# A change to a kernel

A Trainium2 kernel in raw Bass. Each change is traced through the code before it is run; then its result is given, and at the end why.

## The inputs

From the reference program:

~~~python
kernel_name = 'mk_seq_postln_d1_jaxref_r8_9871b7'
_drawn_inputs = setup_inputs
def setup_inputs(seed: int=0):
    np.random.seed(seed)
    _w = jnp.asarray
    def _L0_attn_setup():
        import jax, jax.numpy as jnp
        import numpy as np
        N_LAYER = 12
        N_HEAD = 16
        N_EMBD = 128
        key = jax.random.key(seed)
        k0, k1, k2 = jax.random.split(key, 3)
        B, T, C = (4, 256, N_EMBD)
        inputs_embeds = jax.random.normal(k0, (B, T, C), dtype=jnp.float32)
        Wqkv = jax.random.normal(k1, (N_LAYER, 3 * C, C), dtype=jnp.float32) * 0.0002
        bqkv = jnp.zeros((N_LAYER, 3 * C), dtype=jnp.float32)
        Wproj = jax.random.normal(k2, (N_LAYER, C, C), dtype=jnp.float32) * 0.0002
        bproj = jnp.zeros((N_LAYER, C), dtype=jnp.float32)
        return {'inputs_embeds': inputs_embeds, 'Wqkv': Wqkv, 'bqkv': bqkv, 'Wproj': Wproj, 'bproj': bproj}
    _L0_attn_in = _L0_attn_setup()
    def _L0_ffn_setup():
        import jax, jax.numpy as jnp
        import numpy as np
        DIM = 128
        HIDDEN = 384
        SCALE = 1.0 / 127.0
        def _dequant(w_int, dtype):
            return w_int.astype(dtype) * jnp.asarray(SCALE, dtype)
        key = jax.random.key(seed)
        k_x, k_g, k_u, k_d = jax.random.split(key, 4)
        x = jax.random.normal(k_x, (4, 256, DIM), dtype=jnp.float32)
        w_gate = jax.random.randint(k_g, (HIDDEN, DIM), -127, 128, dtype=jnp.int32)
        w_up = jax.random.randint(k_u, (HIDDEN, DIM), -127, 128, dtype=jnp.int32)
        w_down = jax.random.randint(k_d, (DIM, HIDDEN), -127, 128, dtype=jnp.int32)
        return {'x': x, 'w_gate': w_gate, 'w_up': w_up, 'w_down': w_down}
    _L0_ffn_in = _L0_ffn_setup()
    _d = {'L0_attn_inputs_embeds': _L0_attn_in['inputs_embeds'], 'L0_attn_Wqkv': _L0_attn_in['Wqkv'], 'L0_attn_bqkv': _L0_attn_in['bqkv'], 'L0_attn_Wproj': _L0_attn_in['Wproj'], 'L0_attn_bproj': _L0_attn_in['bproj'], 'L0_ffn_w_gate': _L0_ffn_in['w_gate'], 'L0_ffn_w_up': _L0_ffn_in['w_up'], 'L0_ffn_w_down': _L0_ffn_in['w_down']}
    _x0 = _d['L0_attn_inputs_embeds']
    _d['L0_attn_inputs_embeds'] = jax.random.normal(jax.random.fold_in(jax.random.key(seed), 1), (16, 256, 128), dtype=_x0.dtype)
    del _x0
    return _d
def setup_inputs(seed=0):
    import zlib
    import numpy as np
    out = dict(_drawn_inputs(seed))
    spreads = {'L0_attn_bqkv': (0.0, 0.8), 'L0_attn_bproj': (0.0, 0.1)}
    factors = {'L0_attn_Wqkv': 8.0, 'L0_attn_Wproj': 8.0}
    for name, (base, spread) in spreads.items():
        noise = np.random.default_rng([zlib.crc32(name.encode()), seed]).standard_normal(out[name].shape)
        drawn = base * np.exp(spread * noise) if base else spread * noise
        out[name] = jnp.asarray(drawn.astype(out[name].dtype))
    for name, factor in factors.items():
        out[name] = (out[name] * factor).astype(out[name].dtype)
    return out
~~~

## The kernel

This version passes the check below. Parts that the changes do not touch are left out, as marked.

~~~python
from contextlib import ExitStack
import numpy as np
import concourse.bass as bass
from concourse import mybir
F32 = mybir.dt.float32
F32R = mybir.dt.float32r
I32 = mybir.dt.int32
ALU = mybir.AluOpType
ACT = mybir.ActivationFunctionType
AX_X = mybir.AxisListType.X
P = 128
LAYERS = 12
BATCHES = 16
# ... lines 14 to 16 left out
QUAD = 32
QUADS = P // QUAD
GROUPS = 4
GB = BATCHES // GROUPS
PAIRS = BATCHES // 2
HIDDEN = 384
HC = HIDDEN // P
TILES = BATCHES * T // P
CT = 4
CHUNKS = TILES // CT
EPS = 1e-5
# ... lines 28 to 36 stand in the diff
WQ, WK, WV, WP = 0, QUADS * P, (QUADS + 1) * P, (QUADS + 2) * P
BQ = (QUADS + 3) * P
BK, BV, BP = BQ + QUAD, BQ + QUAD + P, BQ + QUAD + 2 * P
WCOLS = BP + 1
C_ID, C_PROJ, C_BLK, C_HOT = 0, P, 2 * P, 2 * P + QUAD
# ... lines 42 to 45 left out
S_H, S_B, S_MU, SCOLS = 0, P, 2 * P, 2 * P + 2
def build(nc, x_tok, x_chan, weights, ffn_weights, consts, out):
    x_v = x_tok.rearrange("p (t c) -> p t c", t=TILES)
    out_v = out.rearrange("(n t p) c -> n p t c", p=P, t=CT)
    with ExitStack() as ctx:
        def sb(name, shape, dt=F32):
            return ctx.enter_context(nc.sbuf_tensor(name, shape, dt))
        def sem(name):
            return ctx.enter_context(nc.semaphore(name))
        ps = ctx.enter_context(nc.psum_tensor("ps", [P, 8, 512], F32))
        WARM_BANK = 7
        HALF_BANKS = (slice(0, 4), slice(4, 8))
        GK_BANKS = (2, 3, 0, 1)
        ROWS_BANK = 6
# ... lines 60 to 66 stand in the diff
        NUB_BANKS = (0, 1, 2, 3)
        Z_FIRST_BANKS = (3, 0)
        Z_BANK, HT_BANK, DOWN_BANK = 4, 5, 6
        GATE_BANKS, UP_BANKS = (0, 2, 7), (1, 3, 0)
        cst = sb("cst", [P, CCOLS])
        ident = cst[:, C_ID:C_ID + P]
        project = cst[:, C_PROJ:C_PROJ + P]
        blk = cst[:, C_BLK:C_BLK + QUAD]
# ... lines 75 to 78 left out
        xchan = sb("xchan", [P, BATCHES * T])
        gram_raw = sb("gram_raw", [P, BATCHES, P + 1])
        gram = sb("gram", [P, BATCHES, P])
        state_hi = sb("state_hi", [P, BATCHES, SCOLS], F32R)
# ... lines 83 to 90 stand in the diff
        step_hi_f = step_hi[:].bitcast(F32)
        s_rows = sb("s_rows", [P, QUADS, 2 * P])
        s_quad_hi = sb("s_quad_hi", [P, 2 * P], F32R)
        s_quad_lo = sb("s_quad_lo", [P, 2 * P], F32R)
        s_hi = sb("s_hi", [P, QUADS, 2 * P], F32R)
        s_lo = sb("s_lo", [P, QUADS, 2 * P], F32R)
        wq_hi = sb("wq_hi", [P, QUADS * P], F32R)
        wq_lo = sb("wq_lo", [P, QUADS * P], F32R)
        gk = sb("gk", [P, BATCHES, P])
        mt = sb("mt", [P, BATCHES, QUAD])
        a_cent = sb("a_cent", [P, BATCHES, P])
        bqp = sb("bqp", [P, BATCHES, QUAD])
        mbq = sb("mbq", [P, BATCHES])
        rows = sb("rows", [P, 2 * P])
        kdiag = sb("kdiag", [P, GB, P])
        shift = sb("shift", [P, BATCHES, 2])
        means = sb("means", [P, GROUPS * QUAD])
        means_by_group = means[:, :].rearrange("p (g r) -> p g r", r=QUAD)[:, :, 0:2 * GB].rearrange("p g (k b) -> p g k b", k=2)
        mu0 = sb("mu0", [P, BATCHES])
        neg_mu0 = sb("neg_mu0", [P, BATCHES])
# ... lines 111 to 123 left out
        wp_cent = sb("wp_cent", [P, P])
        nu_part = sb("nu_part", [P, GROUPS * QUAD])
        nu_part_own = sb("nu_part_own", [P, GB, P])
        nu_means = sb("nu_means", [P, GROUPS * QUAD])
# ... lines 128 to 145 left out
        bsum = gram_raw[:, :, 0:P]
# ... lines 147 to 153 left out
        x_in = [sem(f"x_in{i}") for i in range(PAIRS)]
# ... lines 155 to 175 left out
        gram_ready = sem("gram_ready")
        mu_ready = sem("mu_ready")
        mu_hi_set = sem("mu_hi_set")
        mu_split = sem("mu_split")
# ... lines 180 to 184 left out
        m_ready = sem("m_ready")
# ... lines 186 to 191 left out
        wq_lo_ready = sem("wq_lo_ready")
        s_low_half_ready = sem("s_low_half_ready")
        s_high_half_ready = sem("s_high_half_ready")
        s_quad_hi_ready = sem("s_quad_hi_ready")
        s_quad_lo_ready = sem("s_quad_lo_ready")
        s_hi_ready = sem("s_hi_ready")
        s_lo_ready = sem("s_lo_ready")
        n_done = sem("n_done")
        step_ready = sem("step_ready")
        step_hi_ready = sem("step_hi_ready")
        step_lo_ready = sem("step_lo_ready")
# ... lines 203 to 211 stand in the diff
        bsum_ready = sem("bsum_ready")
        wp_chain = sem("wp_chain")
        nu_part_ready = sem("nu_part_ready")
# ... lines 215 to 249 left out
        def group(tile, g):
            return tile[:, GB * g:GB * (g + 1), :]
        def loop(eng, count):
            return nc.Fori(0, count, engines=(eng.engine,), hint_back_edge=True)
# ... lines 254 to 267 stand in the diff
            return ps[:, k, P * (b % GB):P * (b % GB + 1)]
        def mu_column(b):
            return means[:, QUAD * (b // GB) + b % GB:QUAD * (b // GB) + b % GB + 1]
        def nu_column(b):
            return nu_part[:, QUAD * (b // GB) + b % GB:QUAD * (b // GB) + b % GB + 1]
        def twice(tile):
            return tile[:, :].rearrange("p (g r) -> p g r", r=QUAD)[:, :, 0:2 * GB].rearrange("p g (k b) -> p g k b", k=2)
        def z_bank(n, t):
            return Z_FIRST_BANKS[t // 2] if isinstance(n, int) and n == 0 else Z_BANK
        def by_group(part):
            return part.rearrange("p (g b) k -> p g k b", b=GB)
        def s_banks(h):
# ... lines 280 to 285 stand in the diff
        scaled = (slice(0, CT // 2), slice(CT // 2, CT - 1))
        def down_half(h):
            return ps[:, (DOWN_BANK, HT_BANK)[h], :].rearrange("p (t c) -> p t c", t=CT)[:, halves[h], :]
        @block.sync
        def _(sp):
            per = TILES // PAIRS
            sp.dma_start(xt[:, x_first[0], :], x_v[:, x_first[0], :]).then_inc(x_in[0], 16)
            for i in range(1, PAIRS, 2):
                sp.dma_start(xt[:, per * i:per * (i + 1), :], x_v[:, per * i:per * (i + 1), :]).then_inc(x_in[i], 16)
            sp.dma_start(w[:, 0, :], weights[0]).then_inc(w_in[0], 16)
            sp.dma_start(cst[:, :], consts).then_inc(cst_in, 16)
            for i in range(2, PAIRS, 2):
                sp.wait_ge(x_in[i], 16)
# ... lines 299 to 305 stand in the diff
                    cols = slice(CT * P * k, CT * P * (k + 1))
                    sp.dma_start(xchan[:, cols], x_chan[:, cols]).then_inc(xchan_in[k], 16)
                if k == LOW_LAYER:
                    sp.wait_ge(low_most_ready, 1)
                    sp.dma_start(low_row[0:1, :], low_most[:, 0:1]).then_inc(low_row_in, 16)
            for c in range(CHUNKS - 1):
                sp.wait_ge(o_ready, c + 2)
                sp.dma_start(out_v[bass.ds(c, 1), :, :, :].rearrange("a p t c -> (a p) t c"),
                             o[:, bass.ds(c * (CT * P), CT * P)].rearrange("p (t c) -> p t c", t=CT)).then_inc(out_done, 16)
            for h in range(2):
                sp.wait_ge(o_ready, CHUNKS + 1 + h)
                sp.dma_start(out_v[CHUNKS - 1][:, scaled[h], :], o_last[:, scaled[h], :]).then_inc(out_done, 16)
            sp.wait_ge(out_done, 16 * (CHUNKS + 2))
        @block.gpsimd
        def _(pool):
            nc.gpsimd.memset(shift[:, :, :], 0.0).then_inc(zeros_set, 1)
# ... lines 322 to 328 stand in the diff
                nc.gpsimd.tensor_tensor(
                    xc[:, slot, :].rearrange("p (b t) -> p b t", b=2),
                    xchan[:, bass.ds(c * (CT * P), CT * P)].rearrange("p (b t) -> p b t", b=2),
                    neg_mu0[:, bass.ds(c * 2, 2)].unsqueeze(2).to_broadcast([P, 2, T]), ALU.add).then_inc(xc_ready, 1)
            def layer(s, at, last, first):
                def low_of_wq():
                    pool.wait_ge(wq_hi_ready, at(1, 1))
                    nc.gpsimd.tensor_tensor(wq_lo[:, :], w[:, s, WQ:WQ + QUADS * P], wq_hi[:, :].bitcast(F32),
                                            ALU.subtract).then_inc(wq_lo_ready, 1)
                def split_quad():
                    pool.wait_ge(s_high_half_ready, at(1, 1))
                    nc.gpsimd.tensor_copy(s_quad_hi[:, :], s_rows[:, QUADS - 1, :]).then_inc(s_quad_hi_ready, 1)
                    pool.wait_ge(s_quad_hi_ready, at(1, 1))
# ... lines 342 to 349 stand in the diff
                    nc.gpsimd.tensor_tensor(bqp[:, :, :], mt[:, :, :],
# ... lines 351 to 357 stand in the diff
                    bq_products()
                    split_quad()
                    for g in range(1, GROUPS):
                        sum_of_b(g)
                    return
                low_of_wq()
                split_quad()
# ... lines 365 to 371 stand in the diff
                    nc.gpsimd.tensor_tensor(wgu_lo[:, :], fw[:, 0:2 * HIDDEN], wgu_hi[:, :].bitcast(F32),
                                            ALU.subtract).then_inc(ffn_w_ready, 1)
                if at(1, 0) == CENTRE_LAYER - 1:
                    pool.wait_ge(cst_in, 16)
                    nc.gpsimd.tensor_copy(own_spread[:, :], own_rows.to_broadcast([P, P])).then_inc(own_spread_ready, 1)
# ... lines 377 to 386 left out
            def norm2(n):
                rstd(n, var2, var2_ready, rstd2, rstd2_ready)
                pool.wait_ge(rstd2_ready, n + 1)
                nc.gpsimd.tensor_tensor(
                    o[:, bass.ds(n * (CT * P), CT * P)].rearrange("p (t c) -> p t c", t=CT), y[:, :, :],
                    rstd2[:, :].unsqueeze(2).to_broadcast([P, CT, P]), ALU.mult).then_inc(o_ready, 1)
# ... lines 393 to 420 left out
        def _(act):
            per = TILES // PAIRS
            act.dma_start(xt[:, x_first[1], :], x_v[:, x_first[1], :]).then_inc(x_in[0], 16)
            for i in range(2, PAIRS, 2):
                act.dma_start(xt[:, per * i:per * (i + 1), :], x_v[:, per * i:per * (i + 1), :]).then_inc(x_in[i], 16)
            nc.scalar.activation(silu_first[:, :], zeros[:, 0:1], ACT.Silu)
            for pair in range(PAIRS):
                act.wait_ge(gram_done, pair + 1)
                nc.scalar.mul(gram_raw[:, 2 * pair:2 * pair + 2, :],
                              ps[:, pair, 0:2 * (P + 1)].rearrange("p (b c) -> p b c", b=2), 1.0 / T).then_inc(gram_copied, 1)
            def layer(s, at, last, first):
                for g in range(GROUPS):
                    act.wait_ge(gk_done, at(GROUPS, g + 1))
# ... lines 434 to 449 stand in the diff
                    act.wait_ge(fw_in, 16)
                    nc.scalar.copy(fw[:, 0:2 * HIDDEN], fw_int[:, 0:2 * HIDDEN]).then_inc(ffn_chain, 1)
                if at(1, 0) == FW_LAYER + 1:
                    act.wait_ge(ffn_chain, 1)
                    nc.scalar.copy(wgu_hi[:, :], fw[:, 0:2 * HIDDEN]).then_inc(ffn_chain, 1)
# ... lines 455 to 467 stand in the diff
                h_high(0)
                step_high(3)
                h_high(1)
                h_high(2)
                h_high(3)
                for e in range(PAIRS):
# ... lines 474 to 481 stand in the diff
                    act.wait_ge(nub_done, 2)
                    nc.scalar.copy(nu_b[:, 2:GB, :], products(NUB_BANKS[0])[:, 2:GB, :]).then_inc(nub_ready, 1)
                else:
                    nc.scalar.copy(group(nu_b, g), products(NUB_BANKS[g])).then_inc(nub_ready, 1)
# ... lines 486 to 494 left out
            def ht_copy(n):
                act.wait_ge(ht_done, n + 1)
                nc.scalar.copy(ht_hi[:, :], ps[:, HT_BANK, :]).then_inc(ht_hi_ready, 1)
            def gate(n, j):
                act.wait_ge(gate_done, n * HC + (j + 1))
                nc.scalar.activation(sg[:, j, :], ps[:, GATE_BANKS[j], :], ACT.Silu, scale=SCALE_W).then_inc(silu_ready, 1)
# ... lines 501 to 512 left out
            nc.scalar.copy(nu_b[:, 0:2, :], products(NUB_FIRST_BANK)[:, 0:2, :]).then_inc(nub_ready, 1)
            act.wait_ge(nu_part_done, 1)
            for b in range(GB):
                nc.scalar.activation(nu_part_own[:, b, :], ps[:, NU_PART_BANK, 0:P], ACT.Copy, scale=one_hot[:, b:b + 1])\
# ... lines 517 to 527 left out
            act.dma_start(out_v[CHUNKS - 1][:, t, :], o_last[:, t, :]).then_inc(out_done, 16)
        @block.vector
# ... lines 530 to 536 stand in the diff
            nc.vector.tensor_copy(means_by_group, gram_raw[:, :, P].rearrange("p (g b) -> p g b", b=GB).unsqueeze(2)
                                  .to_broadcast([P, GROUPS, 2, GB])).then_inc(mu_ready, PAIRS)
            nc.vector.tensor_copy(mu0[:, :], gram_raw[:, :, P]).then_inc(means_ready, 1)
# ... lines 540 to 546 stand in the diff
                                        project.unsqueeze(1).to_broadcast([P, GB, P]), ALU.add).then_inc(a_ready, 1)
            def nu_columns():
                dve.wait_ge(shift_ready, LAYERS)
                nc.vector.tensor_tensor(twice(nu_part), shift[:, :, 0].rearrange("p (g b) -> p g b", b=GB).unsqueeze(2)
                                        .to_broadcast([P, GROUPS, 2, GB]),
                                        mu0[:, :].rearrange("p (g b) -> p g b", b=GB).unsqueeze(2)
                                        .to_broadcast([P, GROUPS, 2, GB]), ALU.add).then_inc(nu_part_ready, 1)
            def layer(s, at, last, first):
                dve.wait_ge(w_in[s], at(8, 16 - 8 * s))
                dve.wait_ge(mean_done, at(1, 1))
                nc.vector.tensor_tensor(rows[:, :], ps[:, ROWS_BANK, 0:2 * P], w[:, s, BK:BK + 2 * P],
                                        ALU.add).then_inc(rows_ready, 1)
                dve.wait_ge(rows_ready, at(1, 1))
                nc.vector.tensor_tensor(kdiag[:, :, :], rows[:, 0:P].unsqueeze(1).to_broadcast([P, GB, P]),
                                        one_hot.unsqueeze(2).to_broadcast([P, GB, P]), ALU.mult).then_inc(kdiag_ready, 1)
# ... lines 562 to 566 left out
                if at(1, 0) == FW_LAYER + 3:
                    dve.wait_ge(wd_meaned, 1)
                    nc.vector.tensor_tensor(wd, wd, wd_mean[:, :].unsqueeze(2).to_broadcast([P, HC, P]),
                                            ALU.subtract).then_inc(ffn_w_ready, 1)
# ... lines 571 to 579 left out
                if at(1, 0) == LAYERS - 2:
                    dve.wait_ge(w_in[1 - s], 16 * LAYERS // 2)
                    nc.vector.tensor_reduce(wp_mean[:, :], w[:, 1 - s, WP:WP + P], AX_X, ALU.add).then_inc(wp_chain, 1)
# ... lines 583 to 585 left out
                    nc.vector.tensor_scalar(wp_cent[:, :], w[:, 1 - s, WP:WP + P], wp_mean[:, :], None,
                                            ALU.subtract).then_inc(wp_chain, 1)
                if last:
                    nc.vector.tensor_copy(twice(nu_means), means_by_group[:, :, 0:1, :].to_broadcast([P, GROUPS, 2, GB]))\
                        .then_inc(nu_means_ready, 1)
                if not last:
                    nc.vector.tensor_copy(by_group(state_hi[:, :, S_MU:SCOLS]), means_by_group).then_inc(mu_hi_set, 1)
# ... lines 593 to 600 stand in the diff
                                            blk.unsqueeze(1).to_broadcast([P, GB, QUAD]), ALU.mult).then_inc(m_ready, 1)
                def take_s():
# ... lines 603 to 625 stand in the diff
                    dve.wait_ge(bqp_ready, at(1, 1))
                    nc.vector.tensor_reduce(mbq[:, :], bqp[:, :, :], AX_X, ALU.add).then_inc(mbq_ready, 1)
# ... lines 628 to 636 left out
                def take_shift():
                    dve.wait_ge(shift_done, at(1, 1))
                    nc.vector.tensor_scalar(shift[:, :, 0], ps[:, SHIFT_BANK, 0:BATCHES], w[:, s, BP:BP + 1], None,
# ... lines 640 to 646 left out
                    return
                for g in range(GROUPS):
# ... lines 649 to 672 stand in the diff
            every_layer(layer)
            def z_part(c, n, slot):
                dve.wait_ge(z_done, n + 1)
                nc.vector.tensor_tensor(
                    z[:, slot].rearrange("p (b t) c -> p b t c", b=2),
                    ps[:, Z_BANK, :].rearrange("p (b t c) -> p b t c", b=2, t=2),
                    nu_b[:, bass.ds(c * 2, 2), :].unsqueeze(2).to_broadcast([P, 2, 2, P]), ALU.add).then_inc(z_ready, 1)
# ... lines 680 to 687 left out
            def ht_part(n):
                dve.wait_ge(ht_hi_ready, n + 1)
                nc.vector.tensor_tensor(ht_lo[:, :], ps[:, HT_BANK, :], ht_hi[:, :].bitcast(F32),
                                        ALU.subtract).then_inc(ht_lo_ready, 1)
            def hid_part(n, j):
                dve.wait_ge(silu_ready, n * HC + (j + 1))
                dve.wait_ge(up_done, n * HC + (j + 1))
                nc.vector.scalar_tensor_tensor(hid[:, j, :], ps[:, UP_BANKS[j], :], SCALE_W, sg[:, j, :],
                                               ALU.mult, ALU.mult).then_inc(hid_ready, 1)
            def y_part(n, slot):
                dve.wait_ge(down_done, n + 1)
                dve.wait_ge(o_ready, n + 1)
                nc.vector.tensor_tensor(y[:, :, :], ps[:, DOWN_BANK, :].rearrange("p (t c) -> p t c", t=CT), h1[:, slot],
# ... lines 701 to 715 left out
            for b, done, ready in ((0, z_half_done, z_half_ready), (1, z_done, z_ready)):
                two = range(2 * b, 2 * b + 2)
                dve.wait_ge(done, 1)
                nc.vector.tensor_tensor(
                    z[:, 0, 2 * b:2 * b + 2, :], ps[:, Z_FIRST_BANKS[b], 2 * P * b:2 * P * (b + 1)].rearrange("p (t c) -> p t c", t=2),
                    nu_b[:, b:b + 1, :].to_broadcast([P, 2, P]), ALU.add).then_inc(ready, 1)
# ... lines 722 to 746 left out
            last_slot, parts = 1, [range(CT)[part] for part in halves]
# ... lines 748 to 757 left out
            for h in range(2):
                dve.wait_ge(rstd2_ready, CHUNKS + h)
                part = scaled[h]
                nc.vector.tensor_tensor(
                    o_last[:, part, :], y[:, part, :],
                    rstd2[:, part].unsqueeze(2).to_broadcast([P, part.stop - part.start, P]), ALU.mult).then_inc(o_ready, 1)
        @block.tensor
        def _(pe):
            def three_pass(dst, l_hi, l_lo, r_hi, r_lo):
                nc.tensor.matmul(dst, l_hi, r_hi, start=True, stop=False)
                nc.tensor.matmul(dst, l_hi, r_lo, start=False, stop=False)
                return nc.tensor.matmul(dst, l_lo, r_hi, start=False, stop=True)
            def keep_warm(count):
                for _ in range(count):
                    nc.tensor.matmul(ps[:, WARM_BANK, 0:P], zeros, zeros, start=True, stop=True)
            keep_warm(WARM_START)
            for pair in range(PAIRS):
                pe.wait_ge(x_in[pair], 16 if pair else 32)
                for k in range(2):
                    for part in range(2):
                        t = 2 * (2 * pair + k) + part
                        last = nc.tensor.matmul(ps[:, pair, k * (P + 1):(k + 1) * (P + 1)], xt[:, t, 0:P], xt[:, t, :],
                                                start=part == 0, stop=part == 1)
                last.then_inc(gram_done, 1)
            def shift_stage(s, n):
                pe.wait_ge(mbq_ready, n)
                nc.tensor.matmul(ps[:, SHIFT_BANK, 0:BATCHES], w[:, s, WP:WP + P], mbq[:, :], start=True, stop=True)\
# ... lines 785 to 789 left out
            def layer(s, at, last_layer, first):
                def gk_stage(g, pairs=(0, 1)):
                    if first:
                        pe.wait_ge(gram_copied, max(2 * g + 2, GK_BANKS[g] + 1))
# ... lines 794 to 800 stand in the diff
                    if 1 in pairs:
                        last.then_inc(gk_done, 1)
                def m_means():
                    for i in range(GROUPS):
                        for q in range(QUADS):
                            own, r = slice(QUAD * i, QUAD * (i + 1)), slice(QUAD * q, QUAD * (q + 1))
                            nc.tensor.matmul(ps[r, M_BANKS[i], 0:P], rows[own, P + QUAD * q:P + QUAD * (q + 1)],
                                             kdiag[own, :, r], start=True, stop=False)
                def m_tokens(g):
                    pe.wait_ge(gk_ready, at(GROUPS, g + 1))
                    for q in range(QUADS):
                        r = slice(QUAD * q, QUAD * (q + 1))
                        last = nc.tensor.matmul(ps[r, M_BANKS[g], 0:P], w[:, s, WV + QUAD * q:WV + QUAD * (q + 1)],
                                                gk[:, GB * g:GB * (g + 1), r], start=False, stop=True)
                    last.then_inc(m_done, 1)
                def rows_stage():
                    pe.wait_ge(mu_ready, at(PAIRS, PAIRS))
# ... lines 818 to 860 stand in the diff
                rows_stage()
# ... lines 862 to 913 stand in the diff
            every_layer(layer)
# ... lines 915 to 922 stand in the diff
                    nc.tensor.matmul(one_product(NUB_FIRST_BANK, b), mu_column(b).to_broadcast([P, P]), step[:, b, :],
                                     start=b == 0, stop=False)
                pe.wait_ge(nu_part_ready, 1)
                for b in range(2):
                    last = nc.tensor.matmul(one_product(NUB_FIRST_BANK, b), nu_column(b).to_broadcast([P, P]), project,
                                            start=False, stop=b == 1)
                last.then_inc(nub_done, 1)
            def nu_part_rows():
                nc.tensor.matmul(ps[:, NU_PART_BANK, 0:P], nu_part[:, :], project, start=True, stop=True).then_inc(nu_part_done, 1)
            def nu_rows():
                for g in range(GROUPS):
                    r = slice(QUAD * g, QUAD * (g + 1))
                    last = nc.tensor.matmul(ps[r, NU_ROWS_BANK, :].rearrange("p (b c) -> p b c", b=GB), nu_means[:, r],
                                            group(step, g), start=True, stop=True)
                last.then_inc(nu_rows_done, 1)
            def nub_stage():
                pe.wait_ge(own_spread_ready, 1)
                pe.wait_ge(nu_split_ready, 1)
                for g in range(GROUPS):
                    r = slice(QUAD * g, QUAD * (g + 1))
                    last = nc.tensor.matmul(products(NUB_BANKS[g]), own_spread[r, :], nu_split[r, :, :], start=True, stop=True)
                last.then_inc(nub_done, 1)
            def z_stage(c, n, slot, tokens=range(CT)):
                pe.wait_ge(xc_ready, n + 1)
                for t in tokens:
                    last = nc.tensor.matmul(
                        ps[:, z_bank(n, t), P * t:P * (t + 1)], xc[:, slot, P * t:P * (t + 1)],
# ... lines 950 to 954 left out
            def ht_stage(n, slot):
                for t in range(CT):
                    pe.wait_ge(h1_ready, n * CT + (t + 1))
                    last = nc.tensor.transpose(ps[:, HT_BANK, P * t:P * (t + 1)], h1[:, slot, t, :], ident)
# ... lines 959 to 995 left out
            pe.wait_ge(step_ready, GROUPS * (LAYERS - 1) + 2)
# ... lines 997 to 1002 left out
            pe.wait_ge(step_ready, GROUPS * LAYERS)
# ... lines 1004 to 1040 left out
            with nc.Else():
                chunks(True)
def lay_out(x, wqkv, bqkv, wproj, bproj, w_gate, w_up, w_down):
# ... lines 1044 to 1050 stand in the diff
    wts[:, :, BQ:BQ + QUAD] = 0
    for h in range(HEADS):
        rows, col = slice(HEAD * h, HEAD * (h + 1)), BQ + HEAD * (h % (QUAD // HEAD))
        wts[:, rows, col:col + HEAD] = bqkv[:, None, rows]
    wts[:, :, BK:BP] = 0
    for g in range(GROUPS):
        wts[:, QUAD * g:QUAD * g + GB, BK:BP] = bqkv[:, None, P:]
    wts[:, :, BP] = bproj
    ffn = np.concatenate([w_gate.T, w_up.T, w_down.T.reshape(HC, P, P).transpose(1, 0, 2).reshape(P, HIDDEN)], axis=1)
    cst = np.zeros((P, CCOLS), f)
    cst[:, C_ID:C_ID + P] = np.eye(P)
    cst[:, C_PROJ:C_PROJ + P] = np.eye(P) - 1.0 / P
    head = np.arange(P) // HEAD
    block = head[:, None] == (np.arange(P)[:, None] // QUAD * QUAD + np.arange(QUAD)) // HEAD
    cst[:, C_BLK:C_BLK + QUAD] = block * f(T * SCALE_ATT)
    for b in range(GB):
        cst[b::QUAD, C_HOT + b] = 1.0
        cst[GB + b::QUAD, C_HOT + b] = -1.0
    cst[:, C_ONE] = 1.0
    for b in range(GB):
        cst[b::QUAD, C_OWN] = 1.0
        cst[GB + b::QUAD, C_OWN] = -1.0
        cst[GB + b::QUAD, C_LOW] = -1.0
    flat = x.reshape(BATCHES * T, P)
    x_tok = np.ones((P, TILES, P + 1), f)
    x_tok[:, :, 0:P] = flat.reshape(TILES, P, P).transpose(1, 0, 2)
    return {
        "x_tok": x_tok.reshape(P, TILES * (P + 1)),
        "x_chan": np.ascontiguousarray(flat.T),
        "weights": wts,
        "ffn_weights": np.ascontiguousarray(ffn),
        "consts": cst,
    }
def kernel(L0_attn_inputs_embeds, L0_attn_Wqkv, L0_attn_bqkv, L0_attn_Wproj, L0_attn_bproj,
# ... lines 1085 to 1087 left out
    arrays = lay_out(*(np.asarray(a) for a in (
# ... lines 1089 to 1096 left out
~~~

## The check

Each version is built for the chip and then run in the instruction-level simulator with its race detector on. The run must end, and the outputs must be finite and agree with the reference within bounds. A version can fail by a data race, a semaphore race, a deadlock, NaN or inf, wrong values, a read of memory that it has not written, or a refusal by the build. The simulator fills memory that was never written with NaN and refuses most reads of bytes that still belong to an earlier tile. The race detector takes semaphore waits and drains, with what follows from them, as order. Queue order serves between TensorE's matmuls and transposes, except in the row-tile case below; on another engine it does not order a compute instruction's write after an earlier compute instruction's read, whatever the distance. It also counts as data races, when nothing orders them, two engines on one PSUM bank and 32-partition quadrant, reads included; two matmuls from different row tiles of one tiling mode into one bank and quadrant; and two Pool instructions in which different Q7 cores both read or both write the same 16 partitions, the cores being counted from each operand's start partition. A wait on an engine's compute instruction covers its earlier compute instructions. Most reads of SBUF or PSUM bytes last written under another tensor's name are refused, padding included.

## Change 1, to the kernel above

~~~diff
--- before.py
+++ after.py
@@ -28,9 +28,6 @@
 WARM_START = 7
 FW_LAYER = 1
 LOW_LAYER = 5
-WHOLE = 2
-SPLIT = BATCHES - WHOLE
-SPLIT_PAIRS = PAIRS - 1
 CENTRE_LAYER = 4
 SCALE_ATT = float(np.float32(1.0) / np.sqrt(np.float32(HEAD)))
 SCALE_W = float(np.float32(1.0 / 127.0))
@@ -60,7 +57,6 @@
         M_BANKS = (6, 7, 4, 5)
         H_BANKS = (0, 1, 4, 5)
         SHIFT_BANK = 3
-        B_WHOLE_BANKS = (6, 7)
         PAIR_BANKS = (slice(2, 4), slice(6, 8), slice(0, 2), slice(4, 6))
         A_BANKS = (0, 1, 7, 6)
         NUB_FIRST_BANK, NU_ROWS_BANK, NU_PART_BANK = 2, 6, 1
@@ -83,8 +79,6 @@
         state_lo = sb("state_lo", [P, BATCHES, SCOLS], F32R)
         state_hi_f = state_hi[:].bitcast(F32)
         state_lo_f = state_lo[:].bitcast(F32)
-        state_whole = sb("state_whole", [P, WHOLE, P + 2])
-        b_whole = sb("b_whole", [P, WHOLE, P])
         step = sb("step", [P, BATCHES, P])
         step_hi = sb("step_hi", [P, BATCHES, P], F32R)
         step_lo = sb("step_lo", [P, BATCHES, P], F32R)
@@ -203,9 +197,6 @@
         h_done = sem("h_done")
         h_hi_ready = sem("h_hi_ready")
         h_lo_ready = sem("h_lo_ready")
-        h_whole_ready = sem("h_whole_ready")
-        b_whole_done = sem("b_whole_done")
-        b_whole_ready = sem("b_whole_ready")
         u_done = sem("u_done")
         b_hi_ready = sem("b_hi_ready")
         b_lo_ready = sem("b_lo_ready")
@@ -254,14 +245,6 @@
         def every_layer(layer):
             for k in range(LAYERS):
                 layer(k % 2, lambda per, count, k=k: per * k + count, k == LAYERS - 1, k == 0)
-        def b_whole_out(b):
-            return ps[:, B_WHOLE_BANKS[b], 2 * P:3 * P]
-        def step_part(tile, q, split=False):
-            two = tile[:, 2 * GB * (q // 2):2 * GB * (q // 2 + 1), :].rearrange("p (g k) c -> p g k c", k=QUADS)[
-                :, :, 2 * (q % 2):2 * (q % 2) + 2, :]
-            return two[:, 0:1] if split and q == GROUPS - 1 else two
-        def split_group(tile, g):
-            return tile[:, GB * g:min(GB * (g + 1), SPLIT), :]
         def products(k):
             return ps[:, k, :].rearrange("p (b c) -> p b c", b=GB)
         def one_product(k, b):
@@ -280,6 +263,8 @@
             return ps[:, HALF_BANKS[h], 0:2 * P]
         def n_banks(h):
             return ps[:, HALF_BANKS[h], 2 * P:4 * P]
+        def n_bank(h, k):
+            return ps[:, HALF_BANKS[h].start + k, 2 * P:4 * P]
         def pair_banks(e):
             return PAIR_BANKS[e % len(PAIR_BANKS)]
         halves = (slice(0, CT // 2), slice(CT // 2, CT))
@@ -299,7 +284,7 @@
             sp.dma_start(w[:, 1, :], weights[1]).then_inc(w_in[1], 16)
             sp.dma_start(fw_int[:, :], ffn_weights).then_inc(fw_in, 16)
             for k in range(LAYERS - 2):
-                sp.wait_ge(n_done, 2 * k + 2)
+                sp.wait_ge(n_done, GROUPS * (k + 1))
                 sp.wait_ge(shift_ready, k + 1)
                 sp.dma_start(w[:, k % 2, :], weights[k + 2]).then_inc(w_in[k % 2], 16)
                 if k < CHUNKS:
@@ -322,7 +307,7 @@
             nc.gpsimd.memset(means[:, :], 0.0).then_inc(zeros_set, 1)
             nc.gpsimd.memset(nu_part[:, :], 0.0).then_inc(zeros_set, 1)
             nc.gpsimd.memset(nu_means[:, :], 0.0).then_inc(zeros_set, 1)
-            nc.gpsimd.memset(state_lo_f[:, :, S_B:SCOLS], 0.0).then_inc(b_lo_ready, SPLIT_PAIRS)
+            nc.gpsimd.memset(state_lo_f[:, :, S_B:SCOLS], 0.0).then_inc(b_lo_ready, PAIRS)
             nc.gpsimd.memset(minus_half[:, :], -0.5).then_inc(o_ready, 1)
             def centre(c, slot):
                 pool.wait_ge(xchan_in[c], 16)
@@ -342,8 +327,8 @@
                     nc.gpsimd.tensor_tensor(s_quad_lo[:, :], s_rows[:, QUADS - 1, :], s_quad_hi[:, :].bitcast(F32),
                                             ALU.subtract).then_inc(s_quad_lo_ready, 1)
                 def sum_of_b(g):
-                    nc.gpsimd.tensor_tensor(split_group(bsum, g), split_group(state_hi_f, g)[:, :, S_B:S_B + P],
-                                            split_group(state_lo_f, g)[:, :, S_B:S_B + P],
+                    nc.gpsimd.tensor_tensor(group(bsum, g), group(state_hi_f, g)[:, :, S_B:S_B + P],
+                                            group(state_lo_f, g)[:, :, S_B:S_B + P],
                                             ALU.add).then_inc(bsum_ready, 1)
                 def bq_products():
                     pool.wait_ge(m_ready, at(GROUPS, GROUPS))
@@ -351,7 +336,7 @@
                                             w[:, s, BQ:BQ + QUAD].unsqueeze(1).to_broadcast([P, BATCHES, QUAD]),
                                             ALU.mult).then_inc(bqp_ready, 1)
                 if last:
-                    pool.wait_ge(b_lo_ready, at(SPLIT_PAIRS, SPLIT_PAIRS))
+                    pool.wait_ge(b_lo_ready, at(PAIRS, PAIRS))
                     pool.wait_ge(kdiag_ready, at(1, 1))
                     sum_of_b(0)
                     low_of_wq()
@@ -365,7 +350,7 @@
                 bq_products()
                 for g in range(GROUPS):
                     pool.wait_ge(step_hi_ready, at(GROUPS, g + 1))
-                    nc.gpsimd.tensor_tensor(step_part(step_lo, g, True), step_part(step, g, True), step_part(step_hi_f, g, True),
+                    nc.gpsimd.tensor_tensor(group(step_lo, g), group(step, g), group(step_hi_f, g),
                                             ALU.subtract).then_inc(step_lo_ready, 1)
                 if at(1, 0) == FW_LAYER + 1:
                     pool.wait_ge(ffn_chain, 2)
@@ -434,16 +419,14 @@
                     nc.scalar.copy(group(gk, g), products(GK_BANKS[g])).then_inc(gk_ready, 1)
                 act.wait_ge(w_in[s], at(8, 16 - 8 * s))
                 if not first:
-                    act.wait_ge(n_done, at(2, 0))
+                    act.wait_ge(n_done, at(GROUPS, 0))
                 nc.scalar.copy(wq_hi[:, :], w[:, s, WQ:WQ + QUADS * P]).then_inc(wq_hi_ready, 1)
                 act.wait_ge(s_done, at(2, 1))
-                nc.scalar.copy(s_rows[:, 0:2, :], s_banks(0)[:, 0:2, :]).then_inc(s_low_half_ready, 1)
+                for i in range(2):
+                    nc.scalar.copy(s_rows[:, i, :], s_banks(0)[:, i, :]).then_inc(s_low_half_ready, 1)
                 act.wait_ge(s_done, at(2, 2))
-                nc.scalar.copy(s_hi[:, 0:2, :], s_banks(1)[:, 0:2, :]).then_inc(s_hi_ready, 1)
-                for b in range(WHOLE):
-                    if not first:
-                        act.wait_ge(b_whole_ready, at(WHOLE, b + 1))
-                    nc.scalar.copy(s_hi[:, 2 + b, :], s_banks(1)[:, 2 + b, :]).then_inc(s_hi_ready, 1)
+                for i in range(0, QUADS, 2):
+                    nc.scalar.copy(s_hi[:, i:i + 2, :], s_banks(1)[:, i:i + 2, :]).then_inc(s_hi_ready, 1)
                 if last:
                     return
                 if at(1, 0) == FW_LAYER:
@@ -455,13 +438,10 @@
                     nc.scalar.mul(fw[:, 2 * HIDDEN:], fw_int[:, 2 * HIDDEN:], SCALE_W).then_inc(wd_scaled, 1)
                 def step_high(g):
                     act.wait_ge(step_ready, at(GROUPS, g + 1))
-                    nc.scalar.copy(step_part(step_hi, g, True), step_part(step, g, True)).then_inc(step_hi_ready, 1)
+                    nc.scalar.copy(group(step_hi, g), group(step, g)).then_inc(step_hi_ready, 1)
                 def h_high(g):
                     act.wait_ge(h_done, at(GROUPS, g + 1))
-                    split = split_group(state_hi, g)[:, :, S_H:S_H + P]
-                    if split.shape[1] < GB:
-                        nc.scalar.copy(state_whole[:, :, 0:P], products(H_BANKS[g])[:, GB - WHOLE:, :]).then_inc(h_whole_ready, 1)
-                    nc.scalar.copy(split, products(H_BANKS[g])[:, 0:split.shape[1], :]).then_inc(h_hi_ready, 1)
+                    nc.scalar.copy(group(state_hi, g)[:, :, S_H:S_H + P], products(H_BANKS[g])).then_inc(h_hi_ready, 1)
                 step_high(0)
                 step_high(1)
                 step_high(2)
@@ -474,8 +454,7 @@
                     two = pair_banks(e)
                     act.wait_ge(u_done, at(PAIRS, e + 1))
                     nc.scalar.copy(gram[:, 2 * e:2 * e + 2, :], ps[:, two, 0:P]).then_inc(gram_ready, 1)
-                    if e < SPLIT_PAIRS:
-                        nc.scalar.copy(state_hi[:, 2 * e:2 * e + 2, S_B:S_B + P], ps[:, two, P:2 * P]).then_inc(b_hi_ready, 1)
+                    nc.scalar.copy(state_hi[:, 2 * e:2 * e + 2, S_B:S_B + P], ps[:, two, P:2 * P]).then_inc(b_hi_ready, 1)
             every_layer(layer)
             def nub_copy(g):
                 if g == 0:
@@ -530,7 +509,6 @@
         def _(dve):
             dve.wait_ge(cst_in, 16)
             nc.vector.tensor_copy(state_hi[:, :, S_B:S_B + P], ident.unsqueeze(1).to_broadcast([P, BATCHES, P])).then_inc(b_set, 1)
-            nc.vector.tensor_copy(b_whole[:, :, :], ident.unsqueeze(1).to_broadcast([P, WHOLE, P])).then_inc(b_whole_ready, WHOLE)
             nc.vector.memset(var1[:, :], 0.0).then_inc(hid_ready, HC)
             dve.wait_ge(gram_copied, PAIRS)
             dve.wait_ge(zeros_set, 4)
@@ -540,7 +518,7 @@
             nc.vector.tensor_scalar(neg_mu0[:, :], gram_raw[:, :, P], -1.0, None, ALU.mult).then_inc(means_ready, 1)
             dve.wait_ge(mu_ready, PAIRS)
             dve.wait_ge(b_set, 1)
-            dve.wait_ge(b_lo_ready, SPLIT_PAIRS)
+            dve.wait_ge(b_lo_ready, PAIRS)
             def a_part(g):
                 dve.wait_ge(a_done, g + 1)
                 nc.vector.tensor_tensor(group(a_cent, g), products(A_BANKS[g]),
@@ -593,8 +571,6 @@
                     dve.wait_ge(mu_hi_set, at(1, 1))
                     nc.vector.tensor_tensor(by_group(state_lo[:, :, S_MU:SCOLS]), means_by_group,
                                             by_group(state_hi_f[:, :, S_MU:SCOLS]), ALU.subtract).then_inc(mu_split, 1)
-                    nc.vector.tensor_copy(state_whole[:, :, P:P + 2].rearrange("p b k -> p k b"),
-                                          means_by_group[:, GROUPS - 1, :, GB - WHOLE:]).then_inc(mu_split, 1)
                 def take_blocks(g):
                     dve.wait_ge(m_done, at(GROUPS, g + 1))
                     nc.vector.tensor_tensor(group(mt, g), ps[:, M_BANKS[g], 0:P].rearrange("p (b i) -> p b i", b=GB),
@@ -603,23 +579,19 @@
                     dve.wait_ge(s_done, at(2, 1))
                     nc.vector.tensor_copy(s_rows[:, 2:4, :], s_banks(0)[:, 2:4, :]).then_inc(s_high_half_ready, 1)
                 def low_of_s(i):
-                    dve.wait_ge(s_hi_ready, at(3, i + 1))
+                    dve.wait_ge(s_hi_ready, at(2, i // 2 + 1))
                     nc.vector.tensor_tensor(s_lo[:, i:i + 2, :], s_banks(1)[:, i:i + 2, :], s_hi[:, i:i + 2, :].bitcast(F32),
                                             ALU.subtract).then_inc(s_lo_ready, 1)
                 def add_identity(g):
-                    if g % 2 == 0:
-                        dve.wait_ge(n_done, at(2, g // 2 + 1))
+                    dve.wait_ge(n_done, at(GROUPS, g + 1))
                     two = slice(2 * (g % 2), 2 * (g % 2) + 2)
-                    nc.vector.tensor_tensor(step_part(step, g), n_banks(g // 2)[:, two, :].rearrange("p k (g c) -> p g k c", g=2),
+                    nc.vector.tensor_tensor(group(step, g).rearrange("p (k b) c -> p k b c", k=2),
+                                            n_banks(g // 2)[:, two, :].rearrange("p k (b c) -> p k b c", b=2),
                                             (project if last else ident).unsqueeze(1).unsqueeze(1).to_broadcast([P, 2, 2, P]),
                                             ALU.add).then_inc(step_ready, 1)
                 for g in range(GROUPS):
                     take_blocks(g)
                 take_s()
-                if not first:
-                    for b in range(WHOLE):
-                        dve.wait_ge(b_whole_done, at(WHOLE, b + 1) - WHOLE)
-                        nc.vector.tensor_copy(b_whole[:, b, :], b_whole_out(b)).then_inc(b_whole_ready, 1)
                 low_of_s(0)
                 low_of_s(2)
                 def bq_sums():
@@ -649,24 +621,18 @@
                     if g == 1:
                         take_shift()
                     dve.wait_ge(h_hi_ready, at(GROUPS, g + 1))
-                    high = split_group(state_hi_f, g)[:, :, S_H:S_H + P]
-                    nc.vector.tensor_tensor(split_group(state_lo, g)[:, :, S_H:S_H + P],
-                                            products(H_BANKS[g])[:, 0:high.shape[1], :], high, ALU.subtract).then_inc(h_lo_ready, 1)
+                    nc.vector.tensor_tensor(group(state_lo, g)[:, :, S_H:S_H + P], products(H_BANKS[g]),
+                                            group(state_hi_f, g)[:, :, S_H:S_H + P], ALU.subtract).then_inc(h_lo_ready, 1)
                 dve.wait_ge(shift_ready, at(1, 1))
                 for e in range(PAIRS):
                     two = pair_banks(e)
-                    if e < SPLIT_PAIRS:
-                        dve.wait_ge(b_hi_ready, at(SPLIT_PAIRS, e + 1))
-                    else:
-                        dve.wait_ge(gram_ready, at(PAIRS, PAIRS))
                     place = 2 * (e % 2)
-                    cols = slice(S_MU, SCOLS) if e < SPLIT_PAIRS else slice(P, P + 2)
+                    dve.wait_ge(u_done, at(PAIRS, e + 1))
                     nc.vector.tensor_tensor(means_by_group[:, e // 2, :, place:place + 2],
-                                            ps[:, two, cols].rearrange("p b k -> p k b"),
+                                            ps[:, two, S_MU:SCOLS].rearrange("p b k -> p k b"),
                                             shift[:, 2 * e:2 * e + 2, :].rearrange("p b k -> p k b"),
                                             ALU.add).then_inc(mu_ready, 1)
-                    if e == SPLIT_PAIRS:
-                        return
+                    dve.wait_ge(b_hi_ready, at(PAIRS, e + 1))
                     nc.vector.tensor_tensor(state_lo[:, 2 * e:2 * e + 2, S_B:S_B + P], ps[:, two, P:2 * P],
                                             state_hi_f[:, 2 * e:2 * e + 2, S_B:S_B + P],
                                             ALU.subtract).then_inc(b_lo_ready, 1)
@@ -794,7 +760,7 @@
                     elif 0 in pairs:
                         pe.wait_ge(gram_ready, at(PAIRS, 2 * g + 2) - PAIRS)
                     if g % 2 == 0:
-                        pe.wait_ge(b_lo_ready, at(SPLIT_PAIRS, 5 + g))
+                        pe.wait_ge(b_lo_ready, at(PAIRS, 5 + g))
                     for b in range(GB * g + 2 * pairs[0], GB * g + 2 * pairs[-1] + 2):
                         last = nc.tensor.matmul(one_product(GK_BANKS[g], b), gram_raw[:, b, 0:P] if first else gram[:, b, :],
                                                 w[:, s, WK:WK + P], start=True, stop=True)
@@ -818,43 +784,39 @@
                     nc.tensor.matmul(ps[:, ROWS_BANK, 0:2 * P], means[:, :], w[:, s, WK:WK + 2 * P], start=True, stop=True)\
                         .then_inc(mean_done, 1)
                 def s_stage(h):
+                    pe.wait_ge(m_ready, at(GROUPS, GROUPS if h else 2))
                     for j in range(2):
-                        pe.wait_ge(m_ready, at(GROUPS, GROUPS if h else j + 1))
-                        for i in range(QUADS):
-                            r = slice(QUAD * i, QUAD * (i + 1))
-                            place = GB * (2 * h + j)
-                            last = nc.tensor.matmul(s_banks(h)[:, i, P * j:P * (j + 1)],
-                                                    mt[r, place:place + QUADS, :].rearrange("p b i -> p (b i)"),
-                                                    wp_cent[r, :] if last_layer else w[r, s, WP:WP + P],
-                                                    start=True, stop=True)
+                        for k in range(QUADS):
+                            b = 2 * (QUADS * h + k) + j
+                            for i in range(QUADS):
+                                own, r = slice(QUAD * i, QUAD * (i + 1)), QUAD * ((i + k) % QUADS)
+                                last = nc.tensor.matmul(ps[r:r + QUAD, HALF_BANKS[h].start + k, P * j:P * (j + 1)], mt[own, b, :],
+                                                        wp_cent[own, :] if last_layer else w[own, s, WP:WP + P],
+                                                        start=True, stop=True)
                     last.then_inc(s_done, 1)
-                def b_whole_stage():
-                    pe.wait_ge(b_whole_ready, at(WHOLE, 0))
-                    for b in range(WHOLE):
-                        nc.tensor.matmul(b_whole_out(b), step[:, SPLIT + b, :], b_whole[:, b, :],
-                                         start=True, stop=True).then_inc(b_whole_done, 1)
                 def n_stage(h):
-                    if h == 0:
-                        pe.wait_ge(s_low_half_ready, at(1, 1))
-                        pe.wait_ge(s_high_half_ready, at(1, 1))
-                    else:
-                        pe.wait_ge(s_lo_ready, at(2, 2))
-                    for i in range(QUADS):
-                        quad = slice(P * i, P * (i + 1))
-                        f32 = w[:, s, WQ + P * i:WQ + P * (i + 1)]
-                        s_parts = (s_hi[:, i, :], s_lo[:, i, :]) if h else (s_quad_hi[:, :], s_quad_lo[:, :])
-                        if h or i == QUADS - 1:
-                            parts = ((wq_hi[:, quad], s_parts[0]), (wq_lo[:, quad], s_parts[0]), (wq_hi[:, quad], s_parts[1]))
+                    for k in range(QUADS):
+                        turned = slice(P * k, P * (k + 1))
+                        out_k = n_bank(h, k)
+                        if h == 0 and k < QUADS - 1:
+                            if k < 2:
+                                pe.wait_ge(s_low_half_ready, at(2, k + 1))
+                            else:
+                                pe.wait_ge(s_high_half_ready, at(1, 1))
+                            last = nc.tensor.matmul(out_k, w[:, s, WQ + P * k:WQ + P * (k + 1)], s_rows[:, k, :], start=True, stop=True)
+                        elif h == 0:
+                            pe.wait_ge(s_quad_hi_ready, at(1, 1))
+                            nc.tensor.matmul(out_k, wq_hi[:, turned], s_quad_hi[:, :], start=True, stop=False)
+                            pe.wait_ge(wq_lo_ready, at(1, 1))
+                            nc.tensor.matmul(out_k, wq_lo[:, turned], s_quad_hi[:, :], start=False, stop=False)
+                            pe.wait_ge(s_quad_lo_ready, at(1, 1))
+                            last = nc.tensor.matmul(out_k, wq_hi[:, turned], s_quad_lo[:, :], start=False, stop=True)
                         else:
-                            parts = ((f32, s_rows[:, i, :]),)
-                        for p, (left, right) in enumerate(parts):
-                            if h == 0 and len(parts) > 1:
-                                pe.wait_ge((s_quad_hi_ready, wq_lo_ready, s_quad_lo_ready)[p], at(1, 1))
-                            for k in range(QUADS):
-                                r = slice(QUAD * k, QUAD * (k + 1))
-                                last = nc.tensor.matmul(n_banks(h)[:, k, :], left[r, :], right[r, :],
-                                                        start=i == 0 and p == 0, stop=i == QUADS - 1 and p == len(parts) - 1)
-                    last.then_inc(n_done, 1)
+                            if k % 2 == 0:
+                                pe.wait_ge(s_lo_ready, at(2, k // 2 + 1))
+                            last = three_pass(out_k, wq_hi[:, turned], wq_lo[:, turned], s_hi[:, k, :], s_lo[:, k, :])
+                        if k % 2 == 1:
+                            last.then_inc(n_done, 1)
                 pe.wait_ge(w_in[s], at(8, 16 - 8 * s))
                 gk_stage(0)
                 gk_stage(1, pairs=(0,))
@@ -862,52 +824,41 @@
                 gk_stage(1, pairs=(1,))
                 gk_stage(2)
                 gk_stage(3)
-                pe.wait_ge(b_lo_ready, at(SPLIT_PAIRS, SPLIT_PAIRS))
+                pe.wait_ge(b_lo_ready, at(PAIRS, PAIRS))
                 pe.wait_ge(kdiag_ready, at(1, 1))
                 m_means()
                 for g in range(GROUPS):
                     m_tokens(g)
                 s_stage(0)
                 s_stage(1)
-                if not first:
-                    b_whole_stage()
                 if last_layer:
                     low_parts()
                 n_stage(0)
                 n_stage(1)
                 if last_layer:
                     return
-                for q in range(GROUPS):
-                    if q == 2:
+                for g in range(GROUPS):
+                    if g == 2:
                         shift_stage(s, at(1, 1))
-                    pe.wait_ge(step_ready, at(GROUPS, q + 1))
-                    for g in (q // 2 * 2, q // 2 * 2 + 1):
-                        for b in range(GB * g + 2 * (q % 2), GB * g + 2 * (q % 2) + 2):
-                            last = nc.tensor.matmul(one_product(H_BANKS[g], b), gram_raw[:, b, 0:P] if first else gram[:, b, :],
-                                                    step[:, b, :], start=True, stop=True)
-                        if q % 2 == 1:
-                            last.then_inc(h_done, 1)
-                pe.wait_ge(mu_split, at(2, 2))
+                    pe.wait_ge(step_ready, at(GROUPS, g + 1))
+                    for b in range(GB * g, GB * (g + 1)):
+                        last = nc.tensor.matmul(one_product(H_BANKS[g], b), gram_raw[:, b, 0:P] if first else gram[:, b, :],
+                                                step[:, b, :], start=True, stop=True)
+                    last.then_inc(h_done, 1)
+                pe.wait_ge(mu_split, at(1, 1))
                 for e in range(PAIRS):
                     two = pair_banks(e)
                     if e % 2 == 0:
                         pe.wait_ge(h_lo_ready, at(GROUPS, e // 2 + 1))
-                    if e % 4 < 2:
-                        pe.wait_ge(step_lo_ready, at(GROUPS, e // 4 * 2 + e % 2 + 1))
+                        pe.wait_ge(step_lo_ready, at(GROUPS, e // 2 + 1))
                     if e == 0:
                         pe.wait_ge(shift_ready, at(1, 1))
                     if e == 3:
                         pe.wait_ge(h_lo_ready, at(GROUPS, GROUPS))
                     if e >= 4:
-                        pe.wait_ge(b_lo_ready, at(SPLIT_PAIRS, SPLIT_PAIRS + e - 3))
-                    if e == SPLIT_PAIRS:
-                        pe.wait_ge(h_whole_ready, at(1, 1))
+                        pe.wait_ge(b_lo_ready, at(PAIRS, PAIRS + e - 3))
                     for k in range(2):
                         b = 2 * e + k
-                        if b >= SPLIT:
-                            last = nc.tensor.matmul(ps[:, two.start + k, 0:P + 2], step[:, b, :], state_whole[:, b - SPLIT, :],
-                                                    start=True, stop=True)
-                            continue
                         last = three_pass(ps[:, two.start + k, 0:SCOLS], step_hi[:, b, :], step_lo[:, b, :],
                                           state_hi[:, b, :], state_lo[:, b, :])
                     last.then_inc(u_done, 1)
@@ -915,8 +866,7 @@
             def a_stage(g):
                 pe.wait_ge(bsum_ready, g + 1)
                 for b in range(GB * g, GB * (g + 1)):
-                    left = b_whole[:, b - SPLIT, :] if b >= SPLIT else bsum[:, b, :]
-                    last = nc.tensor.matmul(one_product(A_BANKS[g], b), left, step[:, b, :], start=True, stop=True)
+                    last = nc.tensor.matmul(one_product(A_BANKS[g], b), bsum[:, b, :], step[:, b, :], start=True, stop=True)
                 last.then_inc(a_done, 1)
             def nub_first():
                 for b in range(2):
@@ -1044,7 +994,7 @@
     f = np.float32
     wts = np.empty((LAYERS, P, WCOLS), f)
     for r in range(QUADS):
-        wts[:, :, WQ + P * r:WQ + P * (r + 1)] = np.tile(wqkv[:, QUAD * r:QUAD * (r + 1)], (1, QUADS, 1))
+        wts[:, :, WQ + P * r:WQ + P * (r + 1)] = np.roll(wqkv[:, 0:P], QUAD * r, axis=1)
     wts[:, :, WK:WK + P] = wqkv[:, P:2 * P].transpose(0, 2, 1)
     wts[:, :, WV:WV + P] = wqkv[:, 2 * P:3 * P].transpose(0, 2, 1)
     wts[:, :, WP:WP + P] = wproj.transpose(0, 2, 1)
~~~

### Trace

1. Hunks in order.
- `WHOLE`, `SPLIT`, `SPLIT_PAIRS`, `B_WHOLE_BANKS`, `state_whole`, `b_whole` and three semaphores are removed.
- Helpers are removed; `n_bank(h, k)` is added.
- SP: the `n_done` wait becomes `GROUPS * (k + 1)`.
- Pool: the `b_lo_ready` seed becomes `PAIRS`; `sum_of_b` and `step_lo` use whole groups.
- ACT: `n_done` counts 4 per layer, `s_low_half_ready` 2, `s_hi_ready` 2; `b_hi_ready` is raised for all 8 pairs.
- DVE: `mu_split` counts 1 per layer; new waits in `low_of_s` and `add_identity`; the pair loop now waits on `u_done` before the means add and on `b_hi_ready` after it.
- PE: `s_stage` and `n_stage` are rewritten; the H stage runs per group; the u stage always uses `three_pass`; `a_stage` reads `bsum`.
- Host: WQ blocks are rolled instead of tiled.

2. Semaphore counts per layer.
- `n_done`: `if k % 2 == 1` fires at k=1 and 3, for two values of h, so 4. SP waits for 4, 8, … 40; ACT `at(GROUPS, 0)` is 4k; DVE waits for 4k+1 to 4k+4. All are reachable.
- `b_lo_ready`: seed 8, plus 8 per non-last layer, so 8k+8 at the start of layer k. `at(PAIRS, 5+g)` is 8k+5 and 8k+7; `at(PAIRS, PAIRS)` is 8k+8; the u stage needs 8k+9 to 8k+12. At k=11 Pool needs 96 = 8+8·11, which is met.
- `s_low_half_ready`: 2 against `at(2, k+1)` for k=0,1.
- `s_hi_ready`: 2 against `at(2, i//2+1)`, that is 1 and 2.
- `mu_split`: one increment remains against `at(1, 1)`.
- `b_hi_ready`: 8 against `at(PAIRS, e+1)`.
Every count matches its producer, and no wait is left unsatisfiable.

3. The DVE pair loop. The passing code had `dve.wait_ge(b_hi_ready, at(SPLIT_PAIRS, e + 1))` before the means add, or `gram_ready` for the last pair. The new code has only `dve.wait_ge(u_done, at(PAIRS, e + 1))` before reading `ps[:, two, S_MU:SCOLS]`. ACT is released by the same value: `act.wait_ge(u_done, at(PAIRS, e + 1))`, then copies `ps[:, two, 0:P]` into `gram` and `ps[:, two, P:2 * P]` into `state_hi`.

4. By hand, layer 0, e=0: `two` is `slice(2, 4)`. When `u_done` reaches 1, ACT reads banks 2 and 3, columns 0–127 and then 128–255, on all 128 partitions. DVE reads banks 2 and 3, columns 256–257, on all 128 partitions. Does anything order them? DVE's earlier waits are `h_hi_ready` up to 4 and `shift_ready`; `h_hi_ready` covers ACT only up to `h_high(3)`, which precedes its pair loop. ACT waits on nothing from DVE in that loop. The `b_hi_ready` wait now stands after the means add and guards only the `state_lo` subtract. The Trainium skill, "PSUM — Partial Sum Buffer", states that two engines on one bank and quadrant collide, a ScalarE read with a VectorE read included and at disjoint columns too. The check counts the same case as a data race. The pair is unordered for e=0, again for e=4 (banks 2, 3 once more) and for e=7 (`slice(4, 6)`), in layers 0 to 10. This fault follows from printed lines alone.

5. The new `s_stage`, which runs earlier. For h=0, j=0, k=0: b=0, and i=0..3 gives lhsT `mt[own, 0, :]` of 32×32 from partitions 0, 32, 64, 96, with r = 0, 32, 64, 96 in bank 0. The four row tiles write four different quadrants of one bank. For k=1 the bank is 1 and r = 32, 64, 96, 0. At j=1, k=0 row tile i writes quadrant i of bank 0 again, the same row tile as before. Each bank and quadrant is thus written by a single row tile within the stage, so the row-tile rule is kept there. Each matmul has `start=True, stop=True`; the later clear touches bits, not data.

6. Could `s_stage` clash with `m_means`? `m_means` writes bank `M_BANKS[i]` from row tile i, with the same 32×32 tiles, into banks 6, 7, 4, 5, all quadrants. `s_stage(1)` writes banks 4–7 from other row tiles, after `pe.wait_ge(m_ready, at(GROUPS, GROUPS))`; `m_ready` follows `m_done`, which covers the earlier matmuls, so order holds. `s_stage(0)` reads b = 0..7, groups 0 and 1, under `m_ready` ≥ 4k+2. It writes banks 0–3, whose `gk` copies were awaited in `m_tokens` through `gk_ready` 4k+4. The next layer's `m_means` follows `b_lo_ready` 8k+8, downstream of `u_done`. These waits close the question.

7. `n_stage` against readers of the S columns in the same bank.
- h=0, k=0 writes bank 0 after `s_low_half_ready` 1, the ACT copy of bank 0; k=1 writes bank 1 after count 2.
- k=2 writes bank 2 after `s_high_half_ready`, the DVE copy of banks 2 and 3; k=3 is covered by the same wait.
- h=1, k=0,1 write banks 4, 5 after `s_lo_ready` 1, itself after `s_hi_ready` 1; k=2,3 write banks 6, 7 after count 2.
- `low_of_s(0)` reads banks 4, 5 while ACT reads 6, 7: different banks.
- `add_identity(0)` reads banks 0, 1 after `n_done` 1 while PE writes 2, 3.
No two engines share a bank unordered here.

8. H stage per group. g=0 writes bank 0 after `step_ready` 1, which is the DVE read of banks 0, 1; g=1 writes bank 1; `shift_stage` at g=2 writes bank 3 after `step_ready` 2, the read of banks 2, 3; g=2 and g=3 write banks 4, 5 after counts 3 and 4. In the u stage, e=1 writes banks 6, 7; `step_ready` 4 was already awaited. e=3 keeps the wait for `h_lo_ready` 4. For e≥4, `b_lo_ready` covers the DVE subtract of pair e−4, which follows `b_hi_ready` and the means add. Bank reuse is guarded.

9. Values. Bank k, column half j holds batch 2(4h+k)+j, with the S rows of quadrant i at partitions 32·((i+k)%4). `np.roll(wqkv[:, 0:P], QUAD * r, axis=1)` places source row p at (p+32r) mod 128, so block k has the Wq rows of quadrant i at the same partitions. The K=128 contraction sums all four quadrants. `add_identity` maps (k b) of group g to bank 4(g//2)+2(g%2)+k, half b, batch 4g+2k+b, which agrees with `s_stage`. The layout is consistent.

10. New reads. `state_hi[:, 14:16]` gets B from the initial identity copy, H from `h_high(3)` and means from the `mu_hi_set` copy. `state_lo` is seeded by the memset over all batches. `step_hi` and `step_lo` group 3 are now written in full. `bsum` group 3 is written by `sum_of_b(3)` before `a_stage(3)` waits for `bsum_ready` 4. SBUF use shrinks. The bodies of `low_parts` and part of the last-layer DVE code are left out.

11. Weighing. Counts, layout and the rewritten matmul stages close on printed waits. One fault remains: the DVE means add and the ACT copies read the same PSUM banks and quadrants, both released by `u_done` alone. The missing order is structural, so it holds on every schedule and is first met at layer 0, e=0, banks 2 and 3. The forecast is a data race reported as a PSUM bank conflict.

Verdict before the run: it fails with a data race (chance of passing: 3 in 100).

### Result

The version failed with a data race.

~~~text
PsumBankConflict: PSUM bank conflict (core 0): DVE READ(ps) and the earlier Activation READ(ps) both use PSUM bank 2, partitions 0-31, and nothing orders them: the earlier instruction is Activation instruction #32 and engine DVE is only synchronized with Activation instructions through #30.
Prior Instruction I-466 : ACT TensorCopy out=[dt.float32r@state_hi_set+128:[[4128, 128], [258, 2], [1, 128]]] in=[dt.float32@ps_set+1152:[[4096, 128], [512, 2], [1, 128]]]  update:S[b_hi_ready]++1
Current Instruction I-1265 : DVE TensorTensor wait:S[u_done]>=1 out=[dt.float32@means_set:[[128, 128], [4, 2], [1, 2]]] in=[dt.float32@ps_set+1280:[[4096, 128], [1, 2], [512, 2]], dt.float32@shift_set:[[32, 128], [1, 2], [2, 2]]] op=AluOpType.add  update:S[mu_ready]++1
~~~

## Trying a fix

Steps 3 and 4 found this fault. I-1265 is the DVE means add, which waits only for u_done>=1; I-466 is ACT's B copy, ACT instruction #32. They read PSUM bank 2, partitions 0-31, while DVE knows ACT only through #30. The add must wait for b_hi_ready.

~~~diff
--- before.py
+++ after.py
@@ -628,10 +628,9 @@
                     two = pair_banks(e)
                     place = 2 * (e % 2)
-                    dve.wait_ge(u_done, at(PAIRS, e + 1))
+                    dve.wait_ge(b_hi_ready, at(PAIRS, e + 1))
                     nc.vector.tensor_tensor(means_by_group[:, e // 2, :, place:place + 2],
                                             ps[:, two, S_MU:SCOLS].rearrange("p b k -> p k b"),
                                             shift[:, 2 * e:2 * e + 2, :].rearrange("p b k -> p k b"),
                                             ALU.add).then_inc(mu_ready, 1)
-                    dve.wait_ge(b_hi_ready, at(PAIRS, e + 1))
                     nc.vector.tensor_tensor(state_lo[:, 2 * e:2 * e + 2, S_B:S_B + P], ps[:, two, P:2 * P],
                                             state_hi_f[:, 2 * e:2 * e + 2, S_B:S_B + P],
~~~

For pair e, b_hi_ready at 8k+e+1 covers ACT's B copy and its earlier gram copy, and through ACT's own u_done wait the matmuls too. Both DVE reads then follow. ACT raises 8 per layer and in that loop waits only for `u_done`, behind which PE waits, for e≥4, on DVE's subtract of the earlier pair e−4, so no cycle arises. Later ACT copies read other banks until PE rewrites a pair after b_lo_ready. The remaining risk is a hidden fault in the rewritten stages or in left-out last-layer lines; the printed waits show none. Chance of passing: 88 in 100.

The patched version passed the check.

The patched version passes, which confirms that DVE and ACT are now ordered on each pair's banks; it was not run on a chip. The patch cures the fault: both ACT copies of a pair end before the DVE add reads those banks. It gives up only the add's early start on `u_done`, an overlap that the bank rule forbids. No other printed place needs the same mend. No run tested another hunk alone.

## Why change 1 failed

The rule comes from the check and from the Trainium skill, "PSUM — Partial Sum Buffer": two engines on one bank and quadrant collide, reads and disjoint columns included. In the passing kernel `dve.wait_ge(b_hi_ready, at(SPLIT_PAIRS, e + 1))` stood before the add, and `gram_ready` did so for the last pair.

On a chip, overlapping reads would raise `PSUM_COLLISION` and mostly return wrong data, by that page; not run.

The trace in hindsight. Steps 3 and 4 decided it and foretold the engines and the bank. Step 4 names e=0, 4 and 7; by the same waits the two engines are unordered for every e from 0 to 7 in layers 0 to 10. The message reports the `state_hi` copy; step 4 also named the `gram` copy, which the same wait covers. The patched version passes with the other hunks unchanged, which supports steps 2 and 5 to 10 in the simulator only. The message itself confirms that no left-out line ordered the pair it names.

To carry over. When a wait before a PSUM read is moved or switched to the matmul's semaphore, check that a wait still orders the read against every other engine's read or write of the same bank and quadrant; an engine released by the same count is not ordered by it, and disjoint columns do not separate them.
